# A change to a kernel

A Trainium2 kernel in raw Bass. Each change is traced through the code before it is run; then its result is given, and at the end why.

## The inputs

The reference program's inputs, by name, type and shape:

~~~text
x: float32 [64, 32, 512]
itok_B_8_3872: int32 [64]
L0_cond_log_dt: float32 [32]
L0_cond_C: float32 [32, 64, 2]
L0_cond_log_A_real: float32 [32, 64]
L0_cond_A_imag: float32 [32, 64]
L0_cond_D: float32 [32]
L0_ffn_w_gate: float32 [1376, 512]
L0_ffn_w_up: float32 [1376, 512]
L0_ffn_w_down: float32 [512, 1376]
L0_ffn_s_gate: float32 [1]
L0_ffn_s_up: float32 [1]
L0_ffn_s_down: float32 [1]
~~~

## The kernel

This version passes the check below. Parts that the changes do not touch are left out, as marked.

~~~python
from contextlib import ExitStack
import concourse.bass as bass
from concourse import mybir
P = 128
ALU = mybir.AluOpType
ACT = mybir.ActivationFunctionType
AX = mybir.AxisListType
BF16 = mybir.dt.bfloat16
F32 = mybir.dt.float32
I32 = mybir.dt.int32
I16 = mybir.dt.int16
ROUND = 1.5 * 2.0 ** 23
EPS = 1e-5
SQRT7 = 7.0 ** 0.5
LOG2E = 1.4426950408889634
LN2_HI, LN2_LO = 0.693145751953125, 1.42860677e-06
TWO_PI = (6.28125, 0.0019352436065673828, 6.3618434e-08)
HALF_PI = 1.5707963267948966
def adaln_ffn(nc, x, length, log_dt, C, log_A_real, A_imag, Dskip,
              w_gate, w_up, w_down, s_gate, s_up, s_down, out):
    B, H, L = x.shape
    N = log_A_real.shape[1]
    I = w_gate.shape[0]
    assert B * 2 == P and L == 4 * P and N * 2 == P and w_gate.shape[1] == L
    T = B * H // P
    KB = L // P
    IB = -(-I // P)
    IR = I - (IB - 1) * P
    WIDE = IB - 1
    HG = H // 2
    JB = 32
    JA = L // JB
    CH = [(0, 416), (416, 512), (928, I - 928)]
    NC = len(CH)
    IG = -(-IB // 2)
    PARTS = [(0, 4), (4, 8), (8, IB)]
    IT_HALF = 5 * P
    IT_SPLIT = 7
    EARLY = 4
    QUADS = T // 4
    JR = JA + P // JB
    LAG = 5
    XP = L + 8
    IRING = 4
    IW = IB * P
    k_back = nc.dram_tensor("k_back", [HG, 2 * JR, JB], F32, kind="Internal")
    with ExitStack() as ctx:
        def sb(name, shape, dt=F32):
            return ctx.enter_context(nc.sbuf_tensor(name, shape, dt))
        def psum(name):
            return ctx.enter_context(nc.psum_tensor(name, [P, 512], F32))
        def sem(name):
            return ctx.enter_context(nc.semaphore(name))
        gate_ps = [psum("gate_ps0"), psum("gate_ps1")]
        up_ps = [psum("up_ps0"), psum("up_ps1")]
        tr_act_ps = psum("tr_act_ps")
        tr_dve_ps = psum("tr_dve_ps")
        conv_ps = psum("conv_ps")
        down_ps = psum("down_ps")
        wt_ps = [up_ps[0], up_ps[1], gate_ps[0], gate_ps[1]]
        TURNS = (0, 1, 2, 6, 7, 3, 8, 9, 4, 10, 5, 11)
        TURN_BANK = (0, 1, 0, 2, 3, 1, 2, 3, 1, 3, 1, 3)
        COPY_ACT, COPY_DVE = (1, 2, 4, 5, 10), (0, 3, 6, 7, 8, 9, 11)
        def conv_bank(n):
            if n % 2 == 0:
                return conv_ps
            return down_ps if n <= EARLY + 1 else tr_dve_ps
        DOWNS = [()] * LAG + [(m,) for m in range(T - 4 - LAG)] + [(7, 8), (9, 10), (11, 12), (13, 14)]
        def down_bank(n):
            return conv_ps if n in (8, 10, 12, 14) else down_ps
        def down_before(n):
            if n in (0, 8):
                return None
            return n - 2 if n > 8 else n - 1
        ident = sb("ident", [P, P])
        ident_bf = sb("ident_bf", [P, P], BF16)
        averaging = sb("averaging", [P, P])
# ... lines 78 to 101 left out
        c1 = sb("c1", [P, 2, HG])
# ... lines 103 to 105 left out
        d_tail = sb("d_tail", [2 * JR, HG, JB])
# ... lines 107 to 111 left out
        def inner_view(t):
            return t[:].rearrange("p (c l) -> p c l", l=L)
        raw = [inner_view(raw0), inner_view(raw1), raw0[:, 0:KB * I].rearrange("p (k i) -> p k i", i=I)]
        w_int = [inner_view(int0), inner_view(int1), int0[:].rearrange("p (k i) -> p k i", i=IW)]
# ... lines 116 to 120 left out
        wsum = sb("wsum", [P, 3, 3])
        weps = sb("weps", [P, 3])
        winv = sb("winv", [P, 3])
        scl = sb("scl", [P, 3])
        wscale = sb("wscale", [P, 3])
        wscale_dn = sb("wscale_dn", [P, 1])
        len_i = sb("len_i", [P, 1], I32)
# ... lines 128 to 157 left out
        d_loaded = sem("d_loaded")
        rest_loaded = sem("rest_loaded")
        w_loaded = [[sem(f"w_loaded{m}{i}") for i in range(3)] for m in range(3)]
# ... lines 161 to 166 left out
        pool_zeros = sem("pool_zeros")
# ... lines 168 to 171 left out
        dve_step = sem("dve_step")
# ... lines 173 to 176 left out
        early_tables = sem("early_tables")
        rest_tables = sem("rest_tables")
        k_summed = sem("k_summed")
        k_ready = sem("k_ready")
        w_summed = sem("w_summed")
        w_mean_ps = sem("w_mean_ps")
        winv_ready = sem("winv_ready")
        w_rounded = [[sem(f"w_rounded{m}{i}") for i in range(3)] for m in range(3)]
# ... lines 185 to 190 left out
        xt_copied = sem("xt_copied")
# ... lines 192 to 198 left out
        q_copied = sem("q_copied")
# ... lines 200 to 216 left out
        out_ready = sem("out_ready")
        def wait(eng, s, v):
            if v > 0:
                eng.wait_ge(s, v)
        def weight_part(m, i):
            if m == 2:
                return (slice(None), slice(None), slice(0, IT_HALF) if i == 0 else slice(IT_HALF, I))
            return (slice(None), slice(*PARTS[i]), slice(None))
        def head_of(tile, half):
            return half * HG + tile
        def half_rows(half):
            return slice(half * B, (half + 1) * B)
        def x_tile(n):
            pitch = L if n < 4 else XP
            return x_quad[n // 4][:, (n % 4) * pitch:(n % 4) * pitch + L]
        def inner_blocks(i):
            m, g = TURNS[i] // IG, TURNS[i] % IG
            c0, c1 = 2 * g * P, min((2 * g + 2) * P, I)
            bank = wt_ps[TURN_BANK[i]][:].bitcast(I16).rearrange("p (k c) -> p k c", k=KB)
            return (gate_t, up_t)[m][:, :, c0:c1], bank[:, :, 0:c1 - c0]
        def copied(i):
            if i in COPY_ACT:
                return w_act_copied, COPY_ACT.index(i) + 1
            return w_dve_copied, COPY_DVE.index(i) + 1
        def turned_before(i):
            return max((j for j in range(i) if TURN_BANK[j] == TURN_BANK[i]), default=None)
        def raise_powers(tt, settle, cols, k, n, u, v):
            w = pw[:, 0, cols, 0].shape[1]
            us, vs = (t[:, 0:2 * w * n].rearrange("p (c h j) -> p c h j", c=2, j=n) for t in (u, v))
            re, im = (pw[:, c:c + 1, cols, 1:n + 1].broadcast_to([P, 2, w, n]) for c in range(2))
            by = pw[:, :, cols, k:k + 1].broadcast_to([P, 2, w, n])
            tt(us, re, by, ALU.mult)
            settle(tt(vs, im, by, ALU.mult))
            tt(pw[:, 0, cols, k + 1:k + n + 1], us[:, 0], vs[:, 1], ALU.subtract)
            settle(tt(pw[:, 1, cols, k + 1:k + n + 1], us[:, 1], vs[:, 0], ALU.add))
        def left_factors(tt, settle, h0, h1, u, v):
            n = h1 - h0
            cols = slice(2 * h0 + 1, 2 * h1, 2)
            us, vs = (t[:, 0:2 * n * JA].rearrange("p (c h j) -> p c h j", c=2, j=JA) for t in (u, v))
            re, im = (pw[:, c:c + 1, cols, 0:JA].broadcast_to([P, 2, n, JA]) for c in range(2))
            by = cs[:, :, h0:h1].rearrange("p c (h a) -> p c h a", a=1).broadcast_to([P, 2, n, JA])
            tt(us, re, by, ALU.mult)
            settle(tt(vs, im, by, ALU.mult))
            for g in range(2):
                rows = slice(g * N, (g + 1) * N)
                a = slice(g * JR, g * JR + JA)
                tt(ka[0][rows, h0:h1, a][:, :, ::-1], us[rows, 0], vs[rows, 1], ALU.add)
                last = tt(ka[1][rows, h0:h1, a][:, :, ::-1], us[rows, 1], vs[rows, 0], ALU.subtract)
            return last
        PAR_LOADS, REST_LOADS = 5, 5
        K_PARTS = [(0, EARLY), (EARLY, 2 * EARLY), (2 * EARLY, HG)]
        block = ctx.enter_context(nc.Block())
        def load_inner(eng, m, w, i):
            full = w[0:WIDE * P, :].rearrange("(c p) k -> p c k", p=P)
            c0, c1 = PARTS[i]
            eng.dma_start(raw[m][:, c0:min(c1, WIDE), :], full[:, c0:min(c1, WIDE), :]).then_inc(w_loaded[m][i], 16)
            if c1 == IB:
                eng.dma_start(raw[m][0:IR, WIDE, :], w[WIDE * P:I, :]).then_inc(w_loaded[m][i], 16)
        def load_half(eng, q, half):
            h0 = head_of(4 * q, half)
            dst = x_quad[q][half_rows(half), :].rearrange("b (h s) -> b h s", h=4)
            eng.dma_start(dst[:, :, 0:L], x[:, h0:h0 + 4, :]).then_inc(x_loaded[q], 16)
        def load_quad(eng, q):
            for half in range(2):
                load_half(eng, q, half)
        @block.sync
        def _(sp):
            sp.dma_start(par_in[:, 0], log_A_real.rearrange("(g h) n -> h g n", g=2)).then_inc(par_loaded, 16)
            sp.dma_start(par_in[:, 1], A_imag.rearrange("(g h) n -> h g n", g=2)).then_inc(par_loaded, 16)
            sp.dma_start(c_in[:].rearrange("h g n c -> h g (n c)"),
                         C.rearrange("(g h) n c -> h g (n c)", g=2)).then_inc(par_loaded, 16)
            load_inner(sp, 0, w_gate, 1)
            load_inner(sp, 1, w_up, 0)
            load_inner(sp, 1, w_up, 2)
            load_half(sp, 0, 0)
            def store_k(i):
                h0, h1 = K_PARTS[i]
                sp.wait_ge(k_ready, i + 1)
                dst = k_back.ap()[h0:h1].rearrange("h a b -> a h b")
                sp.dma_start(dst, k_sb[:, h0:h1, :]).then_inc(k_stored[i], 16)
                sp.wait_ge(k_stored[i], 16)
            def load_toep(n):
                wait(sp, conv_done, n - 3)
                src = bass.AP(k_back, n * 2 * (L + P), [[1, P], [L + P, 2], [1, L]])
                sp.dma_start(toep[n % 4][:], src).then_inc(toep_loaded[n % 4], 16)
            store_k(0)
            for n in range(EARLY):
                load_toep(n)
            store_k(1)
            load_toep(4)
            def turn_q(n):
                sp.wait_ge(y_rounded, n + 1)
                sp.wait_ge(q_copied, n - 1)
                sp.dma_start_transpose(q_int[n % 2][:], y_int[n % 2][:]).then_inc(q_loaded[n % 2], 16)
            def turn_down(k):
                sp.wait_ge(w_rounded[2][k // 2], k % 2 + 1)
                if k == 0:
                    sp.wait_ge(w_turned, len(TURNS))
                    sp.wait_ge(pads_ready, 1)
                sp.dma_start_transpose(dn_turned[:, k], w_int[2][:, k, :]).then_inc(down_turned[k], 16)
            def store(n):
                sp.wait_ge(out_ready, n + 1)
                for half in range(2):
                    sp.dma_start(out[:, head_of(n, half), :],
                                 o_sb[n % 2][half_rows(half), :]).then_inc(stored[n % 2], 16)
# ... lines 322 to 335 left out
                if m in (2, 3):
                    turn_down(2 * m - 4)
                    turn_down(2 * m - 3)
            for n in DOWNS[T - 1]:
                store(n)
            sp.wait_ge(half_ready, 1)
            for half in range(2):
# ... lines 343 to 347 left out
            sp.wait_ge(half_stored[1], 32)
        @block.gpsimd
        def _(pool):
            nc.gpsimd.memset(ident[:], 0.0).then_inc(pool_consts, 1)
            nc.gpsimd.iota(steps_i, pattern=[[1, L]], base=0, channel_multiplier=0).then_inc(pool_consts, 1)
            pool.wait_ge(pool_consts, 1)
            nc.gpsimd.affine_select(out=ident[:], in_=ident[:], compare_op=ALU.not_equal, fill=1.0, base=0,
                                    pattern=[[-1, P]], channel_multiplier=1).then_inc(pool_consts, 1)
            nc.gpsimd.memset(d_tail[:], 0.0).then_inc(pool_zeros, 1)
            for c in range(2):
                nc.gpsimd.memset(ka[c][:], 0.0).then_inc(pool_zeros, 1)
            pool.wait_ge(pool_zeros, 1)
            for g in range(2):
                row = g * JR + JA - 1
                pool.dma_start(d_tail[row:row + 1, :, JB - 1],
                               Dskip[g * HG:(g + 1) * HG].rearrange("(a h) -> a h", a=1),
                               allow_slow_non_contiguous=True).then_inc(d_loaded, 16)
            for dst, src in (
                (len_i[0:B], length.rearrange("(b a) -> b a", a=1)),
                (len_i[B:P], length.rearrange("(b a) -> b a", a=1)),
                (scl[:, 0:1], bass.AP(s_gate.tensor, 0, [[0, P], [1, 1]])),
                (scl[:, 1:2], bass.AP(s_up.tensor, 0, [[0, P], [1, 1]])),
                (scl[:, 2:3], bass.AP(s_down.tensor, 0, [[0, P], [1, 1]])),
            ):
                pool.dma_start(dst, src).then_inc(rest_loaded, 16)
            steps_done = [0]
            def step(ins):
                ins.then_inc(pool_step, 1)
                steps_done[0] += 1
                pool.wait_ge(pool_step, steps_done[0])
            def both(a):
                return a.broadcast_to([P, 2, HG])
            tt = nc.gpsimd.tensor_tensor
            pool.wait_ge(cs_inputs, 1)
            tt(c1[:], wri[:], both(par[:, 2:3]), ALU.mult)
            step(tt(c2[:], wri[:], both(par[:, 3:4]), ALU.mult))
            tt(cs[:, 0], c1[:, 0], c2[:, 1], ALU.subtract)
            step(tt(cs[:, 1], c1[:, 1], c2[:, 0], ALU.add))
            tt(c1[:], cs[:], both(avec[:, 0:1]), ALU.mult)
            step(tt(c2[:], cs[:], both(avec[:, 1:2]), ALU.mult))
            tt(cs[:, 0], c1[:, 0], c2[:, 1], ALU.add)
            step(tt(cs[:, 1], c2[:, 0], c1[:, 1], ALU.subtract))
            tt(cs[:], cs[:], both(inv_a2[:, 2:3]), ALU.mult).then_inc(cs_ready, 1)
            pool.wait_ge(early_tables, 1)
            pool.wait_ge(cs_ready, 1)
            u, v = o_sb[0], o_sb[1]
            for i, (h0, h1) in enumerate(K_PARTS[1:]):
                wait(pool, rest_tables, i)
                cols = slice(2 * h0, 2 * h1)
                for k in (1, 2, 4, 8):
                    raise_powers(tt, step, cols, k, k, u, v)
                raise_powers(tt, step, slice(2 * h0, 2 * h1, 2), 16, JB - 1 - 16, u, v)
                left_factors(tt, step, h0, h1, u, v).then_inc(rest_tables, 1)
                if i == 0:
                    for j in range(3):
                        pool.wait_ge(w_rounded[1][j], 1)
                    load_quad(pool, 1)
            pool.wait_ge(winv_ready, 3)
            load_quad(pool, 2)
            for i in range(2):
                pool.wait_ge(w_rounded[2][i], 2)
            load_quad(pool, 3)
        @block.tensor
        def _(pe):
            pe.wait_ge(pool_consts, 3)
            pe.wait_ge(par_packed, 1)
            for i in range(5):
                mm = pe.transpose(tr_act_ps[:, i * HG:(i + 1) * HG],
                                  par_in[:, i].rearrange("h g n -> h (g n)"), ident[0:HG, 0:HG])
            mm.then_inc(par_turned, 1)
            def mean(m):
                parts = 2 if m == 2 else 3
                pe.wait_ge(w_summed, 3 * m + parts)
                wait(pe, winv_ready, m)
                if m == 2:
                    pe.wait_ge(y_masked, EARLY + 2)
                for i in range(parts):
                    mm = pe.matmul(down_ps[:, m:m + 1], averaging[:], wsum[:, m, i:i + 1],
                                   start=(i == 0), stop=(i == parts - 1))
                mm.then_inc(w_mean_ps, 1)
            def xt(n):
                pe.wait_ge(x_loaded[n // 4], 32)
                wait(pe, xt_copied, n)
                if n in (2, 3):
                    pe.wait_ge(q_copied, n - 1)
                for i in range(KB):
                    mm = pe.transpose(tr_act_ps[:, i * P:(i + 1) * P], x_tile(n)[:, i * P:(i + 1) * P], ident[:])
                mm.then_inc(xt_turned, 1)
            def conv(n):
                pe.wait_ge(xt_copied, n + 1)
                pe.wait_ge(toep_loaded[n % 4], 16 * (n // 4 + 1))
                wait(pe, y_masked, n - 1)
                if n == 1:
                    pe.wait_ge(winv_ready, 2)
                if n == EARLY + 3:
                    pe.wait_ge(k_ready, 3)
                bank = conv_bank(n)
                for i in range(KB):
                    for half in range(2):
                        mm = pe.matmul(bank[half * B:(half + 1) * B, 0:L - i * P],
                                       x_t[n % 2][:, i, half * B:(half + 1) * B], toep[n % 4][:, half, i * P:L],
                                       start=(i == 0), stop=(i == KB - 1))
                mm.then_inc(conv_done, 1)
            def first_q(n):
                pe.wait_ge(y_rounded, n + 1)
                pe.wait_ge(xt_copied, n + 2)
                for i in range(KB):
                    mm = pe.transpose(tr_act_ps[:, i * P // 2:(i + 1) * P // 2].bitcast(BF16),
                                      y_int[n][:, i * P:(i + 1) * P].bitcast(BF16), ident_bf[:])
                mm.then_inc(q_turned, 1)
            def turn(i):
                m, g = TURNS[i] // IG, TURNS[i] % IG
                pe.wait_ge(w_rounded[m][g // 2], 1)
                if turned_before(i) is not None:
                    pe.wait_ge(*copied(turned_before(i)))
                bank = wt_ps[TURN_BANK[i]][:].bitcast(BF16).rearrange("p (k c) -> p k c", k=KB)
                for c in range(2 * g, min(2 * g + 2, IB)):
                    r = P if c < WIDE else IR
                    o = (c - 2 * g) * P
                    for k in range(KB):
                        mm = pe.transpose(bank[:, k, o:o + r], w_bits[m][0:r, c, k * P:(k + 1) * P],
                                          ident_bf[0:r, 0:r])
                mm.then_inc(w_turned, 1)
            def keep_clock(n):
                for _ in range(n):
                    pe.matmul(conv_ps[:], ident_bf[:], steps[:, 0:L // 2].bitcast(BF16), start=True, stop=True)
            def k_sums(i):
                h0, h1 = K_PARTS[i]
                if i > 0:
                    pe.wait_ge(rest_tables, i)
                for h in range(h0, h1):
                    dst = tr_dve_ps[0:2 * JR, h * JB:(h + 1) * JB]
                    for c in range(2):
                        mm = pe.matmul(dst, ka[c][:, h, :], pw[:, c, 2 * h, :], start=(c == 0), stop=(c == 1))
                mm.then_inc(k_summed, 1)
            mean(0)
            pe.wait_ge(ident_ready, 1)
            turn(0)
            turn(1)
            pe.wait_ge(early_tables, 1)
            k_sums(0)
            mean(1)
            xt(0)
            turn(2)
            turn(3)
            turn(4)
            xt(1)
            turn(5)
            keep_clock(2)
            conv(0)
            turn(6)
            turn(7)
            conv(1)
            first_q(0)
            for i in range(8, len(TURNS)):
                turn(i)
            k_sums(1)
            xt(2)
            def products(m, c):
                c0, cn = CH[c]
                bank = (NC * m + c) % 2
                pe.wait_ge(q_copied, m + 1)
                if m == 0:
                    last = 8 if c == 0 else len(TURNS)
                    pe.wait_ge(w_dve_copied, sum(i < last for i in COPY_DVE))
                    pe.wait_ge(w_act_copied, sum(i < last for i in COPY_ACT))
                wait(pe, relu_done, NC * m + c - 1)
                for i in range(KB):
                    mm = pe.matmul(gate_ps[bank][:, 0:cn], q_t[m % 3][:, i, :], gate_t[:, i, c0:c0 + cn],
                                   start=(i == 0), stop=(i == KB - 1))
                mm.then_inc(gate_done, 1)
                wait(pe, inter_ready, NC * m + c - 1)
                for i in range(KB):
                    mm = pe.matmul(up_ps[bank][:, 0:cn], q_t[m % 3][:, i, :], up_t[:, i, c0:c0 + cn],
                                   start=(i == 0), stop=(i == KB - 1))
                mm.then_inc(up_done, 1)
            def turn_last():
                pe.wait_ge(inter_quant, T)
                for c in range(IT_SPLIT):
                    mm = pe.transpose(tr_act_ps[:, c * P // 2:(c + 1) * P // 2].bitcast(BF16),
                                      inter_q[:, c * P:(c + 1) * P].bitcast(BF16), ident_bf[:])
                mm.then_inc(it_turned, 1)
                pe.wait_ge(last_quant, 1)
                for c in range(IT_SPLIT, IB):
                    r = P if c < WIDE else IR
                    o = (c - IT_SPLIT) * P // 2
                    mm = pe.transpose(tr_dve_ps[0:r, o:o + P // 2].bitcast(BF16),
                                      inter_q[:, c * P:c * P + r].bitcast(BF16), ident_bf[:])
                mm.then_inc(it_turned, 1)
            def down(n):
                if n == T - 2:
                    pe.wait_ge(it_act_copied, 1)
                else:
                    pe.wait_ge(it_copied, n + 1)
                if n == 0:
                    pe.wait_ge(down_copied, KB)
                if n == 8:
                    pe.wait_ge(y_masked, T)
                if down_before(n) is not None:
                    pe.wait_ge(out_ready, down_before(n) + 1)
                bank = down_bank(n)
                for c in range(IB):
                    r = P if c < WIDE else IR
                    mm = pe.matmul(bank[:], i_t[n % 2][0:r, c, :], down_t[0:r, c, :],
                                   start=(c == 0), stop=(c == IB - 1))
                mm.then_inc(down_done, 1)
            def last_down():
                pe.wait_ge(it_copied, T - 1)
                for half in range(2):
                    cols = slice(half * L // 2, (half + 1) * L // 2)
                    for c in range(IB):
                        if c == IT_SPLIT and half == 0:
                            pe.wait_ge(it_act_copied, 2)
                        r = P if c < WIDE else IR
                        mm = pe.matmul(gate_ps[half][:, 0:L // 2], i_t[1][0:r, c, :], down_t[0:r, c, cols],
                                       start=(c == 0), stop=(c == IB - 1))
                    mm.then_inc(half_done, 1)
            for m in range(T):
                products(m, 0)
                products(m, 1)
                if m == 0:
                    conv(2)
                    first_q(1)
                if m == 1:
                    k_sums(2)
                if m == 2:
                    mean(2)
                if m > 0 and m + EARLY < T:
                    xt(m + EARLY)
                products(m, 2)
                if m == 0:
                    xt(3)
                    conv(3)
                    xt(EARLY)
                for n in DOWNS[m]:
                    if n < T - 2:
                        down(n)
# ... lines 585 to 590 left out
        def _(act):
            for g in range(2):
                act.dma_start(ldt_in[:, g:g + 1],
                              log_dt[g * HG:(g + 1) * HG].rearrange("(h a) -> h a", a=1)).then_inc(par_loaded, 16)
            load_inner(act, 0, w_gate, 0)
            load_inner(act, 0, w_gate, 2)
            act.wait_ge(dve_consts, 1)
            nc.scalar.activation(warm[:], averaging[:, 0:1], ACT.Abs)
            load_inner(act, 1, w_up, 1)
            load_half(act, 0, 1)
            def weight_sum(m, i):
                act.wait_ge(w_loaded[m][i], 32 if i == 2 else 16)
                if i == 2:
                    act.wait_ge(dve_consts, m + 2)
                nc.scalar.activation(w_bits[m][weight_part(m, i)], raw[m][weight_part(m, i)], ACT.Abs,
                                     accum_out=wsum[:, m, i:i + 1]).then_inc(w_summed, 1)
            def weight_round(m, i):
                act.wait_ge(winv_ready, m + 1)
                cut = weight_part(m, i)
                nc.scalar.activation(w_int[m][cut], raw[m][cut], ACT.Copy,
                                     scale=winv[:, m:m + 1]).then_inc(w_rounded[m][i], 1)
            def down_round(k):
                act.wait_ge(winv_ready, 3)
                nc.scalar.activation(w_int[2][:, k, 0:I], raw[2][:, k, :], ACT.Copy,
                                     scale=winv[:, 2:3]).then_inc(w_rounded[2][k // 2], 1)
            def weight_copy(i):
                act.wait_ge(w_turned, i + 1)
                dst, src = inner_blocks(i)
                nc.scalar.activation(dst, src, ACT.Sign).then_inc(w_act_copied, 1)
            def xt_copy(n):
                act.wait_ge(xt_turned, n + 1)
                wait(act, conv_done, n - 1)
                nc.scalar.copy(x_t[n % 2][:].rearrange("p k t -> p (k t)"), tr_act_ps[:]).then_inc(xt_copied, 1)
            def y_sum(n):
                act.wait_ge(y_masked, n + 1)
                nc.scalar.activation(y_abs[:], y[n % 3][:], ACT.Abs, accum_out=ysum[n % 2][:]).then_inc(y_summed, 1)
            def y_round(n):
                act.wait_ge(yscale_ready, n + 1)
                if n >= 4:
                    act.wait_ge(q_loaded[n % 2], 16 * (n // 2 - 1))
                elif n >= 2:
                    act.wait_ge(q_turned, n - 1)
                nc.scalar.activation(y_int[n % 2][:], y[n % 3][:], ACT.Copy, scale=yscale[n % 2][:]
                                     ).then_inc(y_rounded, 1)
            for i in range(3):
                weight_sum(0, i)
            weight_sum(1, 0)
            weight_round(0, 0)
            weight_sum(1, 1)
            weight_sum(1, 2)
            weight_round(0, 1)
            xt_copy(0)
            weight_copy(1)
            weight_copy(2)
            weight_copy(4)
            xt_copy(1)
            weight_copy(5)
            act.wait_ge(w_rounded[0][2], 1)
            down_rows = w_down.rearrange("(c p) i -> p c i", p=P)
            for i in range(2):
                s = weight_part(2, i)
                act.dma_start(raw[2][s], down_rows[s]).then_inc(w_loaded[2][i], 16)
            y_sum(0)
            y_round(0)
            y_sum(1)
            weight_copy(10)
            xt_copy(2)
            y_round(1)
            for m in range(T):
                def relu_square(c):
                    cn = CH[c][1]
                    bank = (NC * m + c) % 2
                    act.wait_ge(gate_done, NC * m + c + 1)
                    wait(act, inter_ready, NC * m + c - 1)
                    nc.scalar.activation(g2[bank][:, 0:cn], gate_ps[bank][:, 0:cn], ACT.Relu,
                                         scale=gu_scale[m % 4][:, 0:1]).then_inc(relu_done, 1)
                    act.wait_ge(relu_done, NC * m + c + 1)
                    nc.scalar.activation(g2[bank][:, 0:cn], g2[bank][:, 0:cn],
                                         ACT.Square).then_inc(g2_ready, 1)
                relu_square(0)
                if 1 <= m < T - 2:
                    y_sum(m + 2)
                relu_square(1)
                if m == 0:
                    y_sum(2)
                elif m + 2 < T:
                    y_round(m + 2)
                relu_square(2)
                if m == 0:
                    y_round(2)
                    xt_copy(3)
                if m + EARLY < T:
                    xt_copy(m + EARLY)
                if m < 2:
                    act.wait_ge(w_turned, len(TURNS))
                    weight_sum(2, m)
                if m == 2:
                    down_round(2)
# ... lines 689 to 707 left out
        def _(dve):
            v = nc.vector
            count = [0]
            def mark(ins):
                ins.then_inc(dve_step, 1)
                count[0] += 1
                return count[0]
            def after(n):
                dve.wait_ge(dve_step, n)
            def step(ins):
                after(mark(ins))
            v.memset(pw[:, 0, :, 0], 1.0)
            v.memset(pw[:, 1, :, 0], 0.0)
            v.memset(averaging[:], 1.0 / (I * L)).then_inc(dve_consts, 1)
            for m in range(2):
                v.memset(raw[m][IR:P, WIDE, :], 0.0).then_inc(dve_consts, 1)
            v.memset(inter_q[:, I:IB * P], 0)
            dve.wait_ge(pool_consts, 3)
# ... lines 726 to 735 left out
            FACT = [1.0]
# ... lines 737 to 850 left out
            dve.wait_ge(base_ready, 1)
            def weight_mean(m):
                dve.wait_ge(w_mean_ps, m + 1)
                v.tensor_copy(wscale[:, m:m + 1], down_ps[:, m:m + 1])
                step(v.tensor_scalar(weps[:, m:m + 1], down_ps[:, m:m + 1], EPS, None, ALU.add))
                v.reciprocal(winv[:, m:m + 1], weps[:, m:m + 1]).then_inc(winv_ready, 1)
            weight_mean(0)
            scratch_u, scratch_v = inter[:, 0:128], inter[:, 128:256]
            cols = slice(0, 2 * EARLY)
            for k in (1, 2, 4, 8):
                raise_powers(v.tensor_tensor, step, cols, k, k, scratch_u, scratch_v)
            raise_powers(v.tensor_tensor, step, slice(0, 2 * EARLY, 2), 16, JB - 1 - 16, scratch_u, scratch_v)
            dve.wait_ge(cs_ready, 1)
            dve.wait_ge(pool_zeros, 3)
            left_factors(v.tensor_tensor, step, 0, EARLY, scratch_u, scratch_v).then_inc(early_tables, 1)
            def weight_round(m, i):
                dve.wait_ge(winv_ready, m + 1)
                cut = weight_part(m, i)
                v.tensor_scalar(w_int[m][cut], raw[m][cut], winv[:, m:m + 1], None,
                                ALU.mult).then_inc(w_rounded[m][i], 1)
            def weight_copy(i):
                dve.wait_ge(w_turned, i + 1)
                dst, src = inner_blocks(i)
                v.tensor_scalar(dst, src, -1.0, 1.0, ALU.max, ALU.min).then_inc(w_dve_copied, 1)
            def down_round(k):
                v.tensor_scalar(w_int[2][:, k, 0:I], raw[2][:, k, :], winv[:, 2:3], None,
                                ALU.mult).then_inc(w_rounded[2][k // 2], 1)
            def down_copy(k):
                dve.wait_ge(down_turned[k], 16)
                v.tensor_scalar(down_t[:, :, k * P:(k + 1) * P], dn_turned[:, k], -1.0, 1.0,
                                ALU.max, ALU.min).then_inc(down_copied, 1)
            def k_copy(i):
                h0, h1 = K_PARTS[i]
                dve.wait_ge(k_summed, i + 1)
                bank = tr_dve_ps[0:2 * JR, :].rearrange("a (h b) -> a h b", b=JB)
                v.tensor_tensor(k_sb[:, h0:h1, :], bank[:, h0:h1, ::-1], d_tail[:, h0:h1, :],
                                ALU.add).then_inc(k_ready, 1)
            def y_mask(n):
                dve.wait_ge(conv_done, n + 1)
                wait(dve, y_rounded, n - 2)
                v.scalar_tensor_tensor(out=y[n % 3][:], in0=steps[:], scalar=lens[:], in1=conv_bank(n)[:, ::-1],
                                       op0=ALU.is_lt, op1=ALU.mult).then_inc(y_masked, 1)
            def y_scale(n):
                dve.wait_ge(y_summed, n + 1)
                wait(dve, y_rounded, n - 1)
                step(v.tensor_scalar(ybe[:], ysum[n % 2][:], 1.0 / (L * SQRT7), EPS / SQRT7, ALU.mult, ALU.add))
                v.tensor_scalar(gu_scale[n % 4][:], wscale[:, 0:2], ysum[n % 2][:], None, ALU.mult)
                v.reciprocal(yscale[n % 2][:], ybe[:]).then_inc(yscale_ready, 1)
            def q_copy(n):
                if n < 2:
                    dve.wait_ge(q_turned, n + 1)
                    src = tr_act_ps[:, 0:L // 2].bitcast(I16)
                else:
                    dve.wait_ge(q_loaded[n % 2], 16 * (n // 2))
                    src = q_int[n % 2][:].rearrange("p k t -> p (k t)")
                wait(dve, up_done, NC * (n - 2))
                v.tensor_scalar(q_t[n % 3][:].rearrange("p k t -> p (k t)"), src,
                                -8.0, 7.0, ALU.max, ALU.min).then_inc(q_copied, 1)
            weight_copy(0)
            dve.wait_ge(d_loaded, 32)
            k_copy(0)
            weight_mean(1)
            weight_round(1, 0)
            weight_round(0, 2)
            weight_copy(3)
            weight_round(1, 1)
            weight_round(1, 2)
            dve.wait_ge(rest_loaded, 16 * REST_LOADS)
            v.tensor_copy(lens[:], len_i[:])
            step(v.scalar_tensor_tensor(out=wscale[:, 0:2], in0=wscale[:, 0:2], scalar=1.0 / L, in1=scl[:, 0:2],
                                        op0=ALU.mult, op1=ALU.mult))
            y_mask(0)
            weight_copy(6)
            weight_copy(7)
            y_scale(0)
            q_copy(0)
            y_mask(1)
            weight_copy(8)
            weight_copy(9)
            y_scale(1)
            weight_copy(11)
            k_copy(1)
            def i_cast(n):
                dve.wait_ge(it_loaded[n % IRING], 16 * (n // IRING + 1))
                wait(dve, down_done, n - 1)
                v.tensor_copy(i_t[n % 2][:], it_int[n % IRING]).then_inc(it_copied, 1)
            def out_add(n):
                dve.wait_ge(down_done, n + 1)
                if n >= 2:
                    dve.wait_ge(stored[n % 2], 32 * (n // 2))
                v.scalar_tensor_tensor(out=o_sb[n % 2][:], in0=down_bank(n)[:], scalar=oscale[:, n:n + 1],
                                       in1=x_tile(n), op0=ALU.mult, op1=ALU.add).then_inc(out_ready, 1)
# ... lines 943 to 949 left out
            for m in range(T):
                def gated(c):
                    c0, cn = CH[c]
                    bank = (NC * m + c) % 2
                    dve.wait_ge(g2_ready, NC * m + c + 1)
                    dve.wait_ge(up_done, NC * m + c + 1)
                    v.scalar_tensor_tensor(out=inter[:, c0:c0 + cn], in0=up_ps[bank][:, 0:cn],
                                           scalar=gu_scale[m % 4][:, 1:2], in1=g2[bank][:, 0:cn],
                                           op0=ALU.mult, op1=ALU.mult).then_inc(inter_ready, 1)
                    dve.wait_ge(inter_ready, NC * m + c + 1)
                    return v.tensor_reduce(imax[:, c:c + 1], inter[:, c0:c0 + cn], AX.X, ALU.max,
                                           apply_absolute_value=True)
                wait(dve, inter_quant, m)
                gated(0)
                if 1 <= m < T - 1:
                    q_copy(m + 1)
                if 1 <= m < T - 2:
                    y_scale(m + 2)
# ... lines 968 to 978 left out
                if m == 1:
                    k_copy(2)
                    dve.wait_ge(w_turned, len(TURNS))
                    v.memset(w_int[2][:, :, I:IW], 0).then_inc(pads_ready, 1)
                if m == 2:
                    weight_mean(2)
                    dve.wait_ge(winv_ready, 3)
                    step(v.scalar_tensor_tensor(out=wscale_dn[:], in0=wscale[:, 2:3], scalar=1.0 / 127.0,
                                                in1=scl[:, 2:3], op0=ALU.mult, op1=ALU.mult))
# ... lines 988 to 999 left out
                if m < T - 1:
                    step(v.reciprocal(iscale[:], gam127[:]))
                    v.tensor_scalar(inter_q[:, 0:I], inter[:], iscale[:], None, ALU.mult).then_inc(inter_quant, 1)
                else:
                    v.reciprocal(iscale[:], gam127[:]).then_inc(iscale_ready, 1)
# ... lines 1005 to 1025 left out
_INS = ['x', 'itok_B_8_3872', 'L0_cond_log_dt', 'L0_cond_C', 'L0_cond_log_A_real', 'L0_cond_A_imag', 'L0_cond_D',
        'L0_ffn_w_gate', 'L0_ffn_w_up', 'L0_ffn_w_down', 'L0_ffn_s_gate', 'L0_ffn_s_up', 'L0_ffn_s_down']
_OUTS = [((64, 32, 512), 'float32')]
def kernel(**inputs):
# ... lines 1030 to 1035 left out
    for name in _INS:
        a = _np.ascontiguousarray(inputs[name])
        arrays[f"in_{name}_dram"] = a
        args.append(nc.dram_tensor(f"in_{name}_dram", a.shape, _mybir.dt.from_np(a.dtype), kind="ExternalInput").ap())
    for i, (shape, dtype) in enumerate(_OUTS):
        dt = _mybir.dt.from_np(_np.dtype(dtype))
        args.append(nc.dram_tensor(f"out_{i}_dram", shape, dt, kind="ExternalOutput").ap())
# ... lines 1043 to 1046 left out
~~~

## The check

Each version is built for the chip and then run in the instruction-level simulator with its race detector on. The run must end, and the outputs must be finite and agree with the reference within bounds. A version can fail by a data race, a semaphore race, a deadlock, NaN or inf, wrong values, a read of memory that it has not written, or a refusal by the build. The simulator fills memory that was never written with NaN and refuses most reads of bytes that still belong to an earlier tile.

## Change 1, to the kernel above

~~~diff
--- before.py
+++ after.py
@@ -57,10 +57,10 @@
         tr_dve_ps = psum("tr_dve_ps")
         conv_ps = psum("conv_ps")
         down_ps = psum("down_ps")
-        wt_ps = [up_ps[0], up_ps[1], gate_ps[0], gate_ps[1]]
-        TURNS = (0, 1, 2, 6, 7, 3, 8, 9, 4, 10, 5, 11)
-        TURN_BANK = (0, 1, 0, 2, 3, 1, 2, 3, 1, 3, 1, 3)
-        COPY_ACT, COPY_DVE = (1, 2, 4, 5, 10), (0, 3, 6, 7, 8, 9, 11)
+        wt_ps = [up_ps[0], up_ps[1], gate_ps[0], gate_ps[1], tr_dve_ps]
+        TURNS = (0, 1, 2, 6, 7, 3, 4, 8, 9, 5, 10, 11)
+        TURN_BANK = (0, 1, 2, 3, 4, 0, 1, 2, 3, 4, 1, 4)
+        COPY_ACT, COPY_DVE = (1, 2, 4, 6, 9, 11), (0, 3, 5, 7, 8, 10)
         def conv_bank(n):
             if n % 2 == 0:
                 return conv_ps
@@ -263,6 +263,8 @@
                 tt(ka[0][rows, h0:h1, a][:, :, ::-1], us[rows, 0], vs[rows, 1], ALU.add)
                 last = tt(ka[1][rows, h0:h1, a][:, :, ::-1], us[rows, 1], vs[rows, 0], ALU.subtract)
             return last
+        def rounds(m, i):
+            return 2 if (m, i) == (0, 0) or m == 2 else 1
         PAR_LOADS, REST_LOADS = 5, 5
         K_PARTS = [(0, EARLY), (EARLY, 2 * EARLY), (2 * EARLY, HG)]
         block = ctx.enter_context(nc.Block())
@@ -270,25 +272,36 @@
             full = w[0:WIDE * P, :].rearrange("(c p) k -> p c k", p=P)
             c0, c1 = PARTS[i]
             eng.dma_start(raw[m][:, c0:min(c1, WIDE), :], full[:, c0:min(c1, WIDE), :]).then_inc(w_loaded[m][i], 16)
-            if c1 == IB:
-                eng.dma_start(raw[m][0:IR, WIDE, :], w[WIDE * P:I, :]).then_inc(w_loaded[m][i], 16)
+        def load_left(eng, m, w):
+            eng.dma_start(raw[m][0:IR, WIDE, :], w[WIDE * P:I, :]).then_inc(w_loaded[m][2], 16)
         def load_half(eng, q, half):
             h0 = head_of(4 * q, half)
             dst = x_quad[q][half_rows(half), :].rearrange("b (h s) -> b h s", h=4)
             eng.dma_start(dst[:, :, 0:L], x[:, h0:h0 + 4, :]).then_inc(x_loaded[q], 16)
-        def load_quad(eng, q):
-            for half in range(2):
-                load_half(eng, q, half)
         @block.sync
         def _(sp):
             sp.dma_start(par_in[:, 0], log_A_real.rearrange("(g h) n -> h g n", g=2)).then_inc(par_loaded, 16)
             sp.dma_start(par_in[:, 1], A_imag.rearrange("(g h) n -> h g n", g=2)).then_inc(par_loaded, 16)
             sp.dma_start(c_in[:].rearrange("h g n c -> h g (n c)"),
                          C.rearrange("(g h) n c -> h g (n c)", g=2)).then_inc(par_loaded, 16)
+            sp.wait_ge(pool_zeros, 1)
+            for g in range(2):
+                row = g * JR + JA - 1
+                sp.dma_start(d_tail[row:row + 1, :, JB - 1],
+                             Dskip[g * HG:(g + 1) * HG].rearrange("(a h) -> a h", a=1),
+                             allow_slow_non_contiguous=True).then_inc(d_loaded, 16)
             load_inner(sp, 0, w_gate, 1)
             load_inner(sp, 1, w_up, 0)
-            load_inner(sp, 1, w_up, 2)
+            load_left(sp, 1, w_up)
             load_half(sp, 0, 0)
+            for dst, src in (
+                (len_i[0:B], length.rearrange("(b a) -> b a", a=1)),
+                (len_i[B:P], length.rearrange("(b a) -> b a", a=1)),
+                (scl[:, 0:1], bass.AP(s_gate.tensor, 0, [[0, P], [1, 1]])),
+                (scl[:, 1:2], bass.AP(s_up.tensor, 0, [[0, P], [1, 1]])),
+                (scl[:, 2:3], bass.AP(s_down.tensor, 0, [[0, P], [1, 1]])),
+            ):
+                sp.dma_start(dst, src).then_inc(rest_loaded, 16)
             def store_k(i):
                 h0, h1 = K_PARTS[i]
                 sp.wait_ge(k_ready, i + 1)
@@ -302,6 +315,10 @@
             store_k(0)
             for n in range(EARLY):
                 load_toep(n)
+            for i in range(3):
+                sp.wait_ge(w_rounded[1][i], rounds(1, i))
+            load_half(sp, 1, 0)
+            load_half(sp, 2, 0)
             store_k(1)
             load_toep(4)
             def turn_q(n):
@@ -336,6 +353,8 @@
                 if m in (2, 3):
                     turn_down(2 * m - 4)
                     turn_down(2 * m - 3)
+                if m == 4:
+                    load_half(sp, 3, 0)
             for n in DOWNS[T - 1]:
                 store(n)
             sp.wait_ge(half_ready, 1)
@@ -348,28 +367,14 @@
             sp.wait_ge(half_stored[1], 32)
         @block.gpsimd
         def _(pool):
+            nc.gpsimd.memset(d_tail[:], 0.0).then_inc(pool_zeros, 1)
             nc.gpsimd.memset(ident[:], 0.0).then_inc(pool_consts, 1)
             nc.gpsimd.iota(steps_i, pattern=[[1, L]], base=0, channel_multiplier=0).then_inc(pool_consts, 1)
             pool.wait_ge(pool_consts, 1)
             nc.gpsimd.affine_select(out=ident[:], in_=ident[:], compare_op=ALU.not_equal, fill=1.0, base=0,
                                     pattern=[[-1, P]], channel_multiplier=1).then_inc(pool_consts, 1)
-            nc.gpsimd.memset(d_tail[:], 0.0).then_inc(pool_zeros, 1)
             for c in range(2):
                 nc.gpsimd.memset(ka[c][:], 0.0).then_inc(pool_zeros, 1)
-            pool.wait_ge(pool_zeros, 1)
-            for g in range(2):
-                row = g * JR + JA - 1
-                pool.dma_start(d_tail[row:row + 1, :, JB - 1],
-                               Dskip[g * HG:(g + 1) * HG].rearrange("(a h) -> a h", a=1),
-                               allow_slow_non_contiguous=True).then_inc(d_loaded, 16)
-            for dst, src in (
-                (len_i[0:B], length.rearrange("(b a) -> b a", a=1)),
-                (len_i[B:P], length.rearrange("(b a) -> b a", a=1)),
-                (scl[:, 0:1], bass.AP(s_gate.tensor, 0, [[0, P], [1, 1]])),
-                (scl[:, 1:2], bass.AP(s_up.tensor, 0, [[0, P], [1, 1]])),
-                (scl[:, 2:3], bass.AP(s_down.tensor, 0, [[0, P], [1, 1]])),
-            ):
-                pool.dma_start(dst, src).then_inc(rest_loaded, 16)
             steps_done = [0]
             def step(ins):
                 ins.then_inc(pool_step, 1)
@@ -398,15 +403,6 @@
                     raise_powers(tt, step, cols, k, k, u, v)
                 raise_powers(tt, step, slice(2 * h0, 2 * h1, 2), 16, JB - 1 - 16, u, v)
                 left_factors(tt, step, h0, h1, u, v).then_inc(rest_tables, 1)
-                if i == 0:
-                    for j in range(3):
-                        pool.wait_ge(w_rounded[1][j], 1)
-                    load_quad(pool, 1)
-            pool.wait_ge(winv_ready, 3)
-            load_quad(pool, 2)
-            for i in range(2):
-                pool.wait_ge(w_rounded[2][i], 2)
-            load_quad(pool, 3)
         @block.tensor
         def _(pe):
             pe.wait_ge(pool_consts, 3)
@@ -421,15 +417,13 @@
                 wait(pe, winv_ready, m)
                 if m == 2:
                     pe.wait_ge(y_masked, EARLY + 2)
-                for i in range(parts):
-                    mm = pe.matmul(down_ps[:, m:m + 1], averaging[:], wsum[:, m, i:i + 1],
-                                   start=(i == 0), stop=(i == parts - 1))
-                mm.then_inc(w_mean_ps, 1)
+                pe.matmul(down_ps[:, 4 * m:4 * m + parts], averaging[:], wsum[:, m, 0:parts],
+                          start=True, stop=True).then_inc(w_mean_ps, 1)
             def xt(n):
                 pe.wait_ge(x_loaded[n // 4], 32)
                 wait(pe, xt_copied, n)
-                if n in (2, 3):
-                    pe.wait_ge(q_copied, n - 1)
+                if n in (2, EARLY):
+                    pe.wait_ge(q_copied, n // 2)
                 for i in range(KB):
                     mm = pe.transpose(tr_act_ps[:, i * P:(i + 1) * P], x_tile(n)[:, i * P:(i + 1) * P], ident[:])
                 mm.then_inc(xt_turned, 1)
@@ -450,14 +444,14 @@
                 mm.then_inc(conv_done, 1)
             def first_q(n):
                 pe.wait_ge(y_rounded, n + 1)
-                pe.wait_ge(xt_copied, n + 2)
+                pe.wait_ge(xt_copied, 2 * n + 2)
                 for i in range(KB):
                     mm = pe.transpose(tr_act_ps[:, i * P // 2:(i + 1) * P // 2].bitcast(BF16),
                                       y_int[n][:, i * P:(i + 1) * P].bitcast(BF16), ident_bf[:])
                 mm.then_inc(q_turned, 1)
             def turn(i):
                 m, g = TURNS[i] // IG, TURNS[i] % IG
-                pe.wait_ge(w_rounded[m][g // 2], 1)
+                pe.wait_ge(w_rounded[m][g // 2], min(g + 1, rounds(m, g // 2)))
                 if turned_before(i) is not None:
                     pe.wait_ge(*copied(turned_before(i)))
                 bank = wt_ps[TURN_BANK[i]][:].bitcast(BF16).rearrange("p (k c) -> p k c", k=KB)
@@ -475,6 +469,8 @@
                 h0, h1 = K_PARTS[i]
                 if i > 0:
                     pe.wait_ge(rest_tables, i)
+                if i == 1:
+                    pe.wait_ge(*copied(len(TURNS) - 1))
                 for h in range(h0, h1):
                     dst = tr_dve_ps[0:2 * JR, h * JB:(h + 1) * JB]
                     for c in range(2):
@@ -482,26 +478,26 @@
                 mm.then_inc(k_summed, 1)
             mean(0)
             pe.wait_ge(ident_ready, 1)
+            pe.wait_ge(early_tables, 1)
+            k_sums(0)
             turn(0)
             turn(1)
-            pe.wait_ge(early_tables, 1)
-            k_sums(0)
             mean(1)
             xt(0)
             turn(2)
+            xt(1)
             turn(3)
+            pe.wait_ge(k_ready, 1)
             turn(4)
-            xt(1)
-            turn(5)
             keep_clock(2)
             conv(0)
+            turn(5)
             turn(6)
             turn(7)
             conv(1)
             first_q(0)
             for i in range(8, len(TURNS)):
                 turn(i)
-            k_sums(1)
             xt(2)
             def products(m, c):
                 c0, cn = CH[c]
@@ -564,21 +560,22 @@
                     mm.then_inc(half_done, 1)
             for m in range(T):
                 products(m, 0)
+                if m > 0 and m + EARLY < T:
+                    xt(m + EARLY)
                 products(m, 1)
                 if m == 0:
+                    k_sums(1)
+                    xt(3)
                     conv(2)
                     first_q(1)
                 if m == 1:
                     k_sums(2)
                 if m == 2:
                     mean(2)
-                if m > 0 and m + EARLY < T:
-                    xt(m + EARLY)
                 products(m, 2)
                 if m == 0:
-                    xt(3)
+                    xt(EARLY)
                     conv(3)
-                    xt(EARLY)
                 for n in DOWNS[m]:
                     if n < T - 2:
                         down(n)
@@ -594,9 +591,11 @@
                               log_dt[g * HG:(g + 1) * HG].rearrange("(h a) -> h a", a=1)).then_inc(par_loaded, 16)
             load_inner(act, 0, w_gate, 0)
             load_inner(act, 0, w_gate, 2)
+            load_left(act, 0, w_gate)
             act.wait_ge(dve_consts, 1)
             nc.scalar.activation(warm[:], averaging[:, 0:1], ACT.Abs)
             load_inner(act, 1, w_up, 1)
+            load_inner(act, 1, w_up, 2)
             load_half(act, 0, 1)
             def weight_sum(m, i):
                 act.wait_ge(w_loaded[m][i], 32 if i == 2 else 16)
@@ -632,28 +631,24 @@
                     act.wait_ge(q_turned, n - 1)
                 nc.scalar.activation(y_int[n % 2][:], y[n % 3][:], ACT.Copy, scale=yscale[n % 2][:]
                                      ).then_inc(y_rounded, 1)
-            for i in range(3):
-                weight_sum(0, i)
-            weight_sum(1, 0)
-            weight_round(0, 0)
-            weight_sum(1, 1)
-            weight_sum(1, 2)
-            weight_round(0, 1)
+            for m in range(2):
+                for i in range(3):
+                    weight_sum(m, i)
             xt_copy(0)
+            weight_round(0, 2)
             weight_copy(1)
             weight_copy(2)
+            xt_copy(1)
             weight_copy(4)
-            xt_copy(1)
-            weight_copy(5)
-            act.wait_ge(w_rounded[0][2], 1)
-            down_rows = w_down.rearrange("(c p) i -> p c i", p=P)
-            for i in range(2):
-                s = weight_part(2, i)
-                act.dma_start(raw[2][s], down_rows[s]).then_inc(w_loaded[2][i], 16)
             y_sum(0)
             y_round(0)
+            weight_copy(6)
+            for i in range(3):
+                act.wait_ge(w_rounded[1][i], rounds(1, i))
+            load_half(act, 1, 1)
             y_sum(1)
-            weight_copy(10)
+            weight_copy(9)
+            weight_copy(11)
             xt_copy(2)
             y_round(1)
             for m in range(T):
@@ -672,15 +667,25 @@
                     y_sum(m + 2)
                 relu_square(1)
                 if m == 0:
+                    xt_copy(3)
+                    for i in range(3):
+                        act.wait_ge(w_rounded[0][i], rounds(0, i))
+                    load_half(act, 2, 1)
+                    down_rows = w_down.rearrange("(c p) i -> p c i", p=P)
+                    for i in range(2):
+                        s = weight_part(2, i)
+                        act.dma_start(raw[2][s], down_rows[s]).then_inc(w_loaded[2][i], 16)
                     y_sum(2)
-                elif m + 2 < T:
+                elif m + EARLY < T:
+                    xt_copy(m + EARLY)
+                if 1 <= m < T - 2:
                     y_round(m + 2)
                 relu_square(2)
                 if m == 0:
                     y_round(2)
-                    xt_copy(3)
-                if m + EARLY < T:
-                    xt_copy(m + EARLY)
+                    xt_copy(EARLY)
+                if m == 4:
+                    load_half(act, 3, 1)
                 if m < 2:
                     act.wait_ge(w_turned, len(TURNS))
                     weight_sum(2, m)
@@ -851,10 +856,10 @@
             dve.wait_ge(base_ready, 1)
             def weight_mean(m):
                 dve.wait_ge(w_mean_ps, m + 1)
-                v.tensor_copy(wscale[:, m:m + 1], down_ps[:, m:m + 1])
-                step(v.tensor_scalar(weps[:, m:m + 1], down_ps[:, m:m + 1], EPS, None, ALU.add))
+                parts = 2 if m == 2 else 3
+                step(v.tensor_reduce(wscale[:, m:m + 1], down_ps[:, 4 * m:4 * m + parts], AX.X, ALU.add))
+                step(v.tensor_scalar(weps[:, m:m + 1], wscale[:, m:m + 1], EPS, None, ALU.add))
                 v.reciprocal(winv[:, m:m + 1], weps[:, m:m + 1]).then_inc(winv_ready, 1)
-            weight_mean(0)
             scratch_u, scratch_v = inter[:, 0:128], inter[:, 128:256]
             cols = slice(0, 2 * EARLY)
             for k in (1, 2, 4, 8):
@@ -906,30 +911,33 @@
                 wait(dve, up_done, NC * (n - 2))
                 v.tensor_scalar(q_t[n % 3][:].rearrange("p k t -> p (k t)"), src,
                                 -8.0, 7.0, ALU.max, ALU.min).then_inc(q_copied, 1)
-            weight_copy(0)
-            dve.wait_ge(d_loaded, 32)
-            k_copy(0)
+            weight_mean(0)
+            for c in (0, 2):
+                v.tensor_scalar(w_int[0][:, c:c + 2, :], raw[0][:, c:c + 2, :], winv[:, 0:1], None,
+                                ALU.mult).then_inc(w_rounded[0][0], 1)
+                if c == 0:
+                    dve.wait_ge(d_loaded, 32)
+                    k_copy(0)
+            weight_round(0, 1)
             weight_mean(1)
             weight_round(1, 0)
-            weight_round(0, 2)
+            weight_copy(0)
+            weight_round(1, 1)
             weight_copy(3)
-            weight_round(1, 1)
             weight_round(1, 2)
             dve.wait_ge(rest_loaded, 16 * REST_LOADS)
             v.tensor_copy(lens[:], len_i[:])
             step(v.scalar_tensor_tensor(out=wscale[:, 0:2], in0=wscale[:, 0:2], scalar=1.0 / L, in1=scl[:, 0:2],
                                         op0=ALU.mult, op1=ALU.mult))
             y_mask(0)
-            weight_copy(6)
+            weight_copy(5)
+            y_scale(0)
             weight_copy(7)
-            y_scale(0)
             q_copy(0)
             y_mask(1)
             weight_copy(8)
-            weight_copy(9)
+            weight_copy(10)
             y_scale(1)
-            weight_copy(11)
-            k_copy(1)
             def i_cast(n):
                 dve.wait_ge(it_loaded[n % IRING], 16 * (n // IRING + 1))
                 wait(dve, down_done, n - 1)
@@ -961,6 +969,8 @@
                                            apply_absolute_value=True)
                 wait(dve, inter_quant, m)
                 gated(0)
+                if m == 0:
+                    k_copy(1)
                 if 1 <= m < T - 1:
                     q_copy(m + 1)
                 if 1 <= m < T - 2:
~~~

### Trace

1. The diff by hunk.
- Head: `wt_ps` gains `tr_dve_ps`; `TURNS`, `TURN_BANK`, `COPY_ACT` and `COPY_DVE` are new.
- `rounds` gives 2 for (0,0) and m=2, else 1. `load_left` splits the last rows from `load_inner`; `load_quad` goes.
- SP takes the `d_tail`, `len_i` and `scl` loads and half of each x quad. ACT takes the other halves. Pool loses its loads and zeroes `d_tail` first.
- PE: `mean` becomes one matmul of 2 or 3 columns at `4*m`. `xt`, `first_q`, `turn` and `k_sums` change waits, and the order changes.
- ACT: sums first, then `weight_round(0, 2)`; copies, x copies and `w_down` loads move.
- DVE: `weight_mean` reduces PSUM. `weight_mean(0)` moves later, an inline two-part round of `w_int[0]` follows, copies move, and `k_copy(1)` moves into m=0.

2. Turn tables. CH bounds I by 1440. Twelve turns mean IG=6, so IB is 11 or 12. ACT copies 1,2,4,6,9,11 and DVE copies 0,3,5,7,8,10: each turn once. Banks: up0 has 0,5; up1 has 1,6,10; gate0 has 2,7; gate1 has 3,8; `tr_dve_ps` has 4,9,11. ACT's program copies 1,2,4,6,9,11 in that order and DVE's copies 0,3,5,7,8,10, so the indices in `copied` match. `turned_before` guards each reuse.

3. Is `tr_dve_ps` safe between `k_sums` and the turns? `k_sums(0)` precedes turn 4, which follows `pe.wait_ge(k_ready, 1)`. `k_sums(1)` waits for `copied(11)`, which is `w_act_copied` 6. `k_sums(2)` in m=1 follows `products(1, 1)`, whose up half waits for `inter_ready` 3. That increment comes after `k_copy(1)` on DVE, since both are in its FIFO. The bank is closed.

4. Round counts. Turn 0 (m0,g0) waits for 1 and reads blocks 0,1. Turn 1 (g1) waits for min(2,2)=2 and reads blocks 2,3. Group g2 waits for min(3,1)=1 on `w_rounded[0][1]`. The DVE loop over c=0,2 gives exactly two increments. Part (0,2) comes from ACT and (0,1) from DVE. These agree.

5. The mean. PE writes `down_ps` columns 0:3, then 4:7 after `winv_ready` 1. `weight_mean` reduces the three columns, waits through `step`, adds EPS, waits through `step`, then issues the reciprocal. A VectorE read of PSUM is legal. `conv(1)` into `down_ps` waits for `winv_ready` 2. Is `winv` itself handed over correctly? The increment sits on `v.reciprocal(winv...)`, and `weight_mean` ends there with no wait.

6. Following that question to the readers. The DVE queue now holds
`v.reciprocal(winv[:, m:m + 1], weps[:, m:m + 1]).then_inc(winv_ready, 1)`
and directly after it
`v.tensor_scalar(w_int[0][:, c:c + 2, :], raw[0][:, c:c + 2, :], winv[:, 0:1], None, ALU.mult)`.
With m=0 and c=0 nothing is between them: `weight_mean(0)` returns and the loop's first statement is the multiply. The helper `weight_round` starts with `dve.wait_ge(winv_ready, m + 1)`, but the loop bypasses the helper. The loop's `dve.wait_ge(d_loaded, 32)` comes after the first multiply.

7. Does FIFO order on VectorE cover it? The Trainium skill's VectorE page says that DRAIN does not make a same-engine read-after-write safe: a `[P,1]` statistic used by the next op as per-partition scalar is read stale unless a semaphore or an intervening op separates them. Here the `[P,1]` result of the reciprocal is the next op's pointer scalar. No earlier wait can cover it: the last one is `step` on the `weps` add, before the reciprocal was issued. The only other DVE reader without the helper, `down_round`, has `dve.wait_ge(winv_ready, 3)` after `weight_mean(2)`. So this pair is an unordered write and read of `winv[:, 0:1]` on every schedule.

8. Of the remaining users of `winv`, ACT's `weight_round(0, 2)` waits for `winv_ready` 1. DVE's `weight_round(0, 1)` and `weight_round(1, 0)` call the helper and wait. Only the new loop is open.

9. Startup deadlock? PE runs `mean(0)`, then `k_sums(0)` on `early_tables`; DVE makes those tables before `weight_mean(0)`. `k_copy(0)` needs `k_summed` 1, already issued, and `d_loaded` 32, from SP after `pool_zeros` 1. That first increment now belongs to the `d_tail` memset. Nothing cycles.

10. m=0. DVE blocks in `k_copy(1)` after `gated(0)`. `products(0, 1)` needs `q_copied` 1 and both copy counts at 6, all earlier. `k_sums(1)` then needs `rest_tables` 1, which Pool produces without any new wait. `xt(3)` needs `xt_copied` 3. ACT's `xt_copy(3)` waits for `conv_done` 2. `conv(2)` and `first_q(1)` with `xt_copied` 4 follow. `xt(4)` waits for `q_copied` 2, whose DVE call in m=0 lies among left-out lines. No printed cycle.

11. Loads. `w_loaded[m][2]` still gets 32 for m=0,1: `load_inner` plus `load_left`. `x_loaded` gets 16 from each half. The SP half of quad 2 now waits only for `w_rounded[1]`; the storage behind `x_quad[2]` is left out, so this stays undecided.

12. Ranking. The missing wait on `winv` is met early, at the first gate rounding, on every schedule, and the two instructions overlap in the very scalar bytes. The quad 2 load is only possible and lies later. The forecast is a data race on `winv[:, 0:1]` between DVE's reciprocal and the c=0 multiply.

Verdict before the run: it fails with a data race (chance of passing: 5 in 100).

### Result

The version failed with a data race.

~~~text
RaceCondition: Single-core race (core 0)
READ(winv) without proper synchronization with prior op WRITE(winv) which is DVE instruction #105, but this READ is only synchronized with DVE instructions through #104.
Prior Instruction I-2176 : DVE Reciprocal wait:S[dve_step]>=63 out=[dt.float32@winv_set:[[3, 128], [1, 1]]] in=[dt.float32@weps_set:[[3, 128], [1, 1]]]  update:S[winv_ready]++1
Current Instruction I-2177 : DVE TensorScalarPtr out=[dt.int16@int0_set:[[5632, 128], [1, 1024]]] in=[dt.float32@raw0_set:[[5632, 128], [1, 1024]], dt.float32@winv_set:[[3, 128], [1, 1]]] op0=AluOpType.mult reverse0=False op1=AluOpType.bypass reverse1=False apply_transpose=False is_tensor_scalar_addr=False is_scalar_tensor_tensor=False is_tensor_tensor_scan=False negate_second_output=False  update:S[w_rounded00]++1
Prior Instruction Traceback:
  File
~~~

## Trying a fix

Steps 6 and 7 found this fault: DVE #105 is I-2176, the reciprocal writing `winv`, and I-2177 is the `c == 0` multiply, updating `w_rounded00`. Its own wait list is empty; the `dve_step` wait of 63 belongs to I-2176. It needs `winv_ready` 1.

~~~diff
--- before.py
+++ after.py
@@ -913,4 +913,5 @@
                                 -8.0, 7.0, ALU.max, ALU.min).then_inc(q_copied, 1)
             weight_mean(0)
+            dve.wait_ge(winv_ready, 1)
             for c in (0, 2):
                 v.tensor_scalar(w_int[0][:, c:c + 2, :], raw[0][:, c:c + 2, :], winv[:, 0:1], None,
~~~

The wait covers the reciprocal's own increment, so both multiplies in the loop read a finished `winv[:, 0:1]`. That increment is already issued ahead on the same queue, so no cycle or new count arises, and the other printed DVE readers have a wait. The remaining risk is a second fault behind this one, chiefly the earlier quad 2 loads, whose storage is left out; likely they lie in the space that `w_rounded[1]` frees. Chance of passing: 85 in 100.

The patched version passed the check.

The pass confirms that this wait removes the reported race and that no further fault stops the check; the patched version was not run on a chip. The patch cures the fault and keeps the whole change. The forecast's placing of quad 2 is a guess at left-out lines, marked "likely". The second multiply needs no wait of its own, and no other printed reader of `winv` is open.

## Why change 1 failed

The rule that decides the case stands in the Trainium skill's VectorE page: DRAIN does not make a same-engine read-after-write safe. Before the change, ACT's `weight_round(0, 0)` rounded this part behind `act.wait_ge(winv_ready, m + 1)`. On trn2 that page measured a `[P,1]` `tensor_reduce` result as the next op's scalar, stale in every trial; a chip would therefore probably be harmed here too, though this exact pair was not run on one.

The trace in hindsight. The verdict was right, and steps 6 and 7 decided it.

Step 11 is false in "now waits only for `w_rounded[1]`": SP has already passed `pool_zeros` 1, `k_ready` 1 and `k_stored[0]` 16 by then. Step 9's "That first increment now belongs to the `d_tail` memset" is false in "now": that memset made the first `pool_zeros` increment before the change too. Its "already issued", of `k_summed` 1, is not secured either: `k_sums(0)` comes after `mean(0)` in PE's program, and after making `early_tables` DVE has waited on PE only for `w_mean_ps` 1, so `k_copy(0)` may have to wait for it. That makes no cycle.

Steps 3 and 10 lean partly on left-out DVE calls, and step 11 on unseen `x_quad` storage. The failing run left these open. The patched version passes with its quad 2 loads and their waits unchanged, so the checker found no fault there.

To carry over. When work moves out of a helper, or from one engine to another, check that a wait still covers each write that it reads. On VectorE, queue order alone does not make a read safe after a write on the same engine; a `[P,1]` scalar produced by the instruction just before is one such case.
